# A change to a kernel

A Trainium2 kernel in raw Bass. Each change is traced through the code before it is run; then its result is given, and at the end why.

## The inputs

From the reference program:

~~~python
kernel_name = 'mk_adaln_d1_jaxref_r8_8ffec9'
~~~

The reference program's inputs, by name, type and shape:

~~~text
L0_attn_hidden_states: float32 [2, 512, 256]
L0_attn_Wq: float32 [2048, 256]
L0_attn_Wk: float32 [512, 256]
L0_attn_Wv: float32 [512, 256]
L0_attn_Wo: float32 [256, 2048]
L0_ffn_gate_w: float32 [8, 256]
L0_ffn_w1: float32 [704, 256]
L0_ffn_w3: float32 [704, 256]
L0_ffn_w2: float32 [256, 704]
L0_ffn_a1: float32 [8, 16, 256]
L0_ffn_b1: float32 [8, 704, 16]
L0_ffn_a3: float32 [8, 16, 256]
L0_ffn_b3: float32 [8, 704, 16]
L0_ffn_a2: float32 [8, 16, 704]
L0_ffn_b2: float32 [8, 256, 16]
L0_c: float32 [2, 256]
L0_wmod: float32 [256, 1536]
~~~

## The kernel

This version passes the check below. Parts that the changes do not touch are left out, as marked.

~~~python
from contextlib import ExitStack
import numpy as np
import concourse.bass as bass
from concourse import mybir
F32 = mybir.dt.float32
F16 = mybir.dt.float16
I32 = mybir.dt.int32
ALU = mybir.AluOpType
ACT = mybir.ActivationFunctionType
AX = mybir.AxisListType
P = 128
B, S, D = 2, 512, 256
H, KVH, HD = 32, 8, 64
HW = HD // 2
F, E, R = 704, 8, 16
T = S // P
DK = D // P
# ... lines 18 to 21 left out
FT = -(-F // P)
# ... lines 23 to 26 left out
ROW_OFF = [896, 1024, 512, 0]
# ... lines 28 to 33 left out
FULL = F // P
FW = (FULL + 1) * P
HALF = F - FULL * P
# ... lines 37 to 44 left out
CHUNK_OF = {c: i for i, c in enumerate(CHUNKS)}
# ... lines 46 to 77 left out
def wait(eng, sem, value):
    if value < 1:
        return
    eng.wait_ge(sem, value)
def wait_apart(eng, sem, value, passed):
    wait(eng, sem, value)
    eng.sem_inc(passed, 1)
def block_kernel(nc, x, chunks, cos, sin, cT, wmod, gateT, out, spill):
    ctx = ExitStack()
    with ctx:
        def sb(name, shape, dt=F32):
            return ctx.enter_context(nc.sbuf_tensor(name, shape, dt))
        def sem(name):
            return ctx.enter_context(nc.semaphore(name))
        ps = ctx.enter_context(nc.psum_tensor("ps", [P, 8, 512], F32))
        S_BANK, PT_BANK, PV_BANK, MISC_BANK = 0, 2, 5, 6
        xs = sb("xs", [P, B * T, D])
        hT = sb("hT", [P, DK, S])
        hT_h, hT_l = (sb(f"hT_{k}", [P, B, DK, S], F16) for k in "hl")
        acc = sb("acc", [P, T, D])
        w_h, w_l = (sb(f"w_{k}", [P, N_CHUNKS, 512], F16) for k in "hl")
        wst = sb("wst", [P, WSLOTS, 512])
        gate_sb = sb("gate_sb", [P, DK, E])
        ident = sb("ident", [P, P])
        gates = sb("gates", [P, 2 * B, D])
        modT = sb("modT", [P, 12, B])
        c_sb = sb("c_sb", [P, DK, B])
        c_e = sb("c_e", [P, DK, B])
        c_s = sb("c_s", [P, DK, B])
        stats = sb("stats", [P, B * T, 6])
        mv = sb("mv", [P, B * T, 2])
        ve = sb("ve", [P, B * T])
        sd = sb("sd", [P, B * T])
        rstd = sb("rstd", [P, B * T])
        nrt = sb("nrt", [P, B * T])
        g_sign = sb("g_sign", [P, 4, B])
        g_abs = sb("g_abs", [P, 4, B])
# ... lines 115 to 120 stand in the diff
        qT = at_sb("qT", [P, 2 * G, S], F16)
        kT_h = at_sb("kT_h", [P, 2, 4, S], F16)
        kT_l = at_sb("kT_l", [P, 2, 4, S], F16)
        cos_sb = at_sb("cos_sb", [P, S])
        sin_sb = at_sb("sin_sb", [P, S])
        raw = at_sb("raw", [P, 2, 2, S])
        rot = at_sb("rot", [P, 2, 2, S])
        rot16 = at_sb("rot16", [P, 2, 2, 2, S], F16)
        prob = at_sb("prob", [P, 2, PROBS])
        ph = at_sb("ph", [P, 2, PROBS], F16)
        pl = at_sb("pl", [P, 2, PROBS], F16)
        vh = at_sb("vh", [P, 2, T, 4, HD + 1], F16)
        vl = at_sb("vl", [P, 2, T, 4, HD], F16)
        causal = at_sb("causal", [P, S])
        least = at_sb("least", [P, 2, T])
        rsum = at_sb("rsum", [P, T])
        on = at_sb("on", [P, 2, T, 2 * HD])
# ... lines 138 to 144 stand in the diff
        av = sb("av", [P, 2, 2, S])
        pr = sb("pr", [P, 2, S])
        tm_h, tm_l = (sb(f"tm_{k}", [P, B, 4, S], F16) for k in "hl")
        gsum_h, gsum_l = (sb(f"gsum_{k}", [P, FT, S], F16) for k in "hl")
        gsum = sb("gsum", [P, 2, S])
        uT = sb("uT", [P, 2, S])
        maskT1 = sb("maskT1", [P, 5, S])
        tm1 = sb("tm1", [P, 4, S])
        av_h, av_l = (sb(f"av_{k}", [P, 2, 2, S], F16) for k in "hl")
        u_h, u_l = (sb(f"u_{k}", [P, S], F16) for k in "hl")
        def over(t, shape):
            flat = t[tuple([slice(None)] * len(t.shape))]
# ... lines 157 to 160 left out
            n = int(np.prod(shape[1:]))
# ... lines 162 to 167 left out
        def chunk_space(t, at, shape):
            flat = t[:, at:N_CHUNKS, :].rearrange("p a b -> p (a b)").bitcast(F32)[:, 0:shape[1] * shape[2]]
# ... lines 170 to 172 left out
        xn = over(prob, [P, T, D])
        xn2 = chunk_space(w_l, FFN_CHUNK, [P, T, D])
        xn_f = over(wst, [P, B * T, D])
        def ffn_cols(t, at, n):
            return t[:, FFN_CHUNK:N_CHUNKS, :].rearrange("p a b -> p (a b)")[:, at:at + n]
        w13_h, w13_l = (ffn_cols(t, 0, 2 * DK * FULL * P).rearrange("p (c k f) -> p c k f", c=2, k=DK) for t in (w_h, w_l))
        w13e_h, w13e_l = (ffn_cols(t, 2 * DK * FULL * P, DK * P).rearrange("p (k f) -> p k f", k=DK) for t in (w_h, w_l))
        b13_h, b13_l = (ffn_cols(t, 2 * DK * F, 2 * FW).rearrange("p (c f) -> p c f", c=2) for t in (w_h, w_l))
        a13_h, a13_l = (ffn_cols(t, 2 * DK * F + 2 * FW, 2 * DK * P).rearrange("p (c k f) -> p c k f", c=2, k=DK)
                        for t in (w_h, w_l))
        def late_cols(t, at, shape):
            flat = t[:, 0:LATE_CHUNKS, :].rearrange("p a b -> p (a b)")[:, at:at + shape[0] * shape[1]]
            return flat.rearrange("p (a b) -> p a b", a=shape[0])
        a2_h, a2_l = (late_cols(t, 0, [FT, P]) for t in (w_h, w_l))
        w2_h, w2_l = (late_cols(t, FT * P, [FT, D]) for t in (w_h, w_l))
        b2_h, b2_l = (late_cols(t, FT * (P + D), [1, D])[:, 0, :] for t in (w_h, w_l))
# ... lines 189 to 193 left out
        ld_x, ld_x1, ld_c, ld_mod, ld_mod2, ld_rope, ld_ffn, ld_late = (
            sem(f"ld_{k}") for k in ("x", "x1", "c", "mod", "mod2", "rope", "ffn", "late"))
        ld_w = [sem(f"ld_chunk{i}") for i in range(WSLOTS)]
        k_ones, s_const = sem("k_ones"), sem("s_const")
        c_exp, c_one, c_rec, c_silu = (sem(f"c_{k}") for k in ("exp", "one", "rec", "silu"))
        mod_mm, mod_sb, mod_add = sem("mod_mm"), sem("mod_sb"), sem("mod_add")
        ln_stat, ln_aggr, ln_eps, ln_sqrt, ln_rec = (sem(f"ln_{k}") for k in ("stat", "aggr", "eps", "sqrt", "rec"))
        ln_n1, ln_rstd, xn_ready, xnT_mm, hT_ready, hh_ready = (
            sem(k) for k in ("ln_n1", "ln_rstd", "xn_ready", "xnT_mm", "hT_ready", "hh_ready"))
        hl_first, hl_second = sem("hl_first"), sem("hl_second")
# ... lines 204 to 209 stand in the diff
        rot_pool, rot_dve, rot_high, low_pool, low_dve = (
            sem(k) for k in ("rot_pool", "rot_dve", "rot_high", "low_pool", "low_dve"))
        rope_dcos, rope_dsub = sem("rope_dcos"), sem("rope_dsub")
        high_first, low_first, k_first = (sem(k) for k in ("high_first", "low_first", "k_first"))
        q_first = [sem(f"q_first{i}") for i in range(2)]
        spilled, q_landed, k_landed = ([sem(f"{k}{i}") for i in range(2)] for k in ("spilled", "q_landed", "k_landed"))
        s_done, maxed, exp_done, pt_done, ph_ready, pl_ready, pv_done = (
            sem(k) for k in ("s_done", "maxed", "exp_done", "pt_done", "ph_ready", "pl_ready", "pv_done"))
        rsum_ready, normed, onh_ready, onl_ready = (sem(k) for k in ("rsum_ready", "normed", "onh_ready", "onl_ready"))
        oT_landed = [sem(f"oT_landed{i}") for i in range(8)]
        op_done, op_added = sem("op_done"), sem("op_added")
        dve_passed, sp_passed = sem("dve_passed"), sem("sp_passed")
        res_mul, res_add, r_mul, r_add = sem("res_mul"), sem("res_add"), sem("r_mul"), sem("r_add")
        fs = {k: sem("f_" + k) for k in (
            "h2", "gate_mm", "lg", "v1", "eq", "rv", "fi", "oh1", "mk2", "v2", "eq2", "rv2", "fi2", "oh2",
            "dv", "ex", "den", "w1", "w2", "wide", "dwide", "mT_mm", "mT", "t_mm", "tm", "tmh", "tml", "tmd_l", "tmd_dve",
            "h2h", "h2l", "h_mm", "silu", "p", "a", "ah", "al", "al_last", "g", "g_last", "gh", "oh_d", "m_mean", "gl", "d_mm", "z_mm", "zm", "u", "uh", "ul",
            "w2_mm", "o_mm", "og", "o")}
        stored = sem("stored")
# ... lines 229 to 237 left out
        def lowered(eng, it):
            if it == 0:
                eng.wait_ge(low_first, 2)
            elif it == 1:
# ... lines 242 to 246 left out
        def query_half(eng, part, c, head):
            at = part * HD + c * HW
            by_head(eng, qT[at:at + HW, head, :], 1, part, c, head).then_inc(q_first[head], 16)
        @block.sync
        def _(sp):
# ... lines 252 to 259 left out
            def fetch_item(it):
# ... lines 261 to 263 left out
                if kind == "q":
                    wait(sp, s_done, 12 * (n - 1))
                    first = 2 if it == 1 else 0
                    at = q_slot(n, 0)
                    sp.dma_start(qT[:, at + first:at + G, :], rows[:, first:]).then_inc(q_landed[n % 2], 16)
                else:
                    wait(sp, s_done, 48 * (n - 1))
                    first = 1 if it == 0 else 0
                    for at in (0, HD):
                        sp.dma_start(kT_h[at:at + HD, n % 2, first:, :], rows[0:HD, first:]).then_inc(k_landed[n % 2], 16)
# ... lines 274 to 293 left out
            sp.dma_start(gate_sb[:, :, :], gateT).then_inc(ld_ffn, 16)
            for c in range(2):
                sp.wait_ge(high_first, c + 1)
                for at in (0, HD):
                    by_head(sp, kT_h[at + c * HW:at + (c + 1) * HW, 0, 0, :], 0, 0, c, 0).then_inc(k_first, 16)
# ... lines 299 to 340 left out
        def _(pe):
# ... lines 342 to 349 left out
            def modulation_products(chs, bank):
                for ch in chs:
                    for k in range(DK):
                        mm = pe.matmul(ps[:, bank, 2 * ch:2 * ch + 2], wm[:, ch // 4, k, ch % 4 * P:(ch % 4 + 1) * P],
# ... lines 354 to 360 left out
            def transpose_rows(k, bank, buf, done, count):
                for t in range(T):
                    if k == 0:
                        pe.wait_ge(xn_ready, count + t + 1)
                    mm = pe.transpose(ps[:, bank, t * P:(t + 1) * P], buf[:, t, k * P:(k + 1) * P], ident[:, :])
                mm.then_inc(done, 1)
# ... lines 367 to 369 left out
            def mm3(o, lh, ll, rh, rl, first, last):
                pe.matmul(o, lh, rh, start=first, stop=False)
                pe.matmul(o, lh, rl, start=False, stop=False)
                return pe.matmul(o, ll, rh, start=False, stop=last)
            def project(step):
# ... lines 375 to 398 left out
                if kind == "v":
                    t = 2 * part + s
                    c = slice(t * P, (t + 1) * P)
                    for k in range(DK):
                        w = slice(k * 256, (k + 1) * 256)
                        mm = mm3(ps[:, bank, s * 256:(s + 1) * 256], hT_h[:, b, k, c], hT_l[:, b, k, c],
                                 w_h[:, ch, w], w_l[:, ch, w], k == 0, k == DK - 1)
                else:
                    w = slice(s * 256 + part * P, s * 256 + (part + 1) * P)
                    mm = mm3(ps[:, bank, :], w_h[:, ch, w], w_l[:, ch, w], hT_h[:, b, s, :], hT_l[:, b, s, :],
                             s == 0, s == DK - 1)
                if s == 1:
                    mm.then_inc(proj_done, 1)
            def scores(m, f):
# ... lines 413 to 428 left out
                for qt in FILLS[f]:
# ... lines 430 to 433 left out
                    mm = pe.matmul(ps[:, bank, off:off + w], qT[:, q_slot(u, j), c], kT_l[:, sg % 2, kv, 0:w],
                                   start=False, stop=True)
                    off += w
                mm.then_inc(s_done, 1)
            def transpose_probs(m):
# ... lines 439 to 442 left out
                for i, qt in enumerate((3, 2, 0, 1)):
# ... lines 444 to 446 left out
                    for kt in range(qt + 1):
                        c = ROW_OFF[qt] + kt * P
                        mm = pe.transpose(ps[:, PT_BANK + c // 512, c % 512:c % 512 + P], prob[:, m % 2, c:c + P], ident[:, :])
                    if i in (0, 3):
                        mm.then_inc(pt_done, 1)
            def values(m):
# ... lines 453 to 465 left out
                for qt in range(T):
                    at = qt * (HD + 1)
                    for kt in range(qt + 1):
                        c = ROW_OFF[qt] + kt * P
                        first, last = kt == 0, kt == qt
                        pe.matmul(ps[:, PV_BANK, at:at + HD + 1], ph[:, m % 2, c:c + P], vh[:, sg % 2, kt, kv, :],
                                  start=first, stop=False)
                        pe.matmul(ps[:, PV_BANK, at:at + HD], ph[:, m % 2, c:c + P], vl[:, sg % 2, kt, kv, :],
                                  start=False, stop=False)
                        mm = pe.matmul(ps[:, PV_BANK, at:at + HD + 1], pl[:, m % 2, c:c + P], vh[:, sg % 2, kt, kv, :],
                                       start=False, stop=last)
                mm.then_inc(pv_done, 1)
            def output(w, t, bank):
# ... lines 479 to 483 left out
                for i in range(4):
                    p = 4 * w + i
                    ch, at = CHUNK_OF["o", p % 16 // 2], p % 2 * D
                    c = slice(t * P, (t + 1) * P)
                    mm = mm3(ps[:, bank, 0:D], oT[:, 0, p % 8, c], oT[:, 1, p % 8, c],
                             w_h[:, ch, at:at + D], w_l[:, ch, at:at + D], i == 0, i == 3)
                mm.then_inc(op_done, 1)
# ... lines 491 to 498 left out
            modulation_products((6, 7), 1)
            project(19)
            modulation((8, 9), 1)
            def gates_transposed(i, bank):
                pe.wait_ge(g_wide, i + 1)
                for c in range(2 * B):
# ... lines 505 to 519 stand in the diff
                if n == HEADS - 2:
                    pe.wait_ge(op_added, (n - 10) // 2)
                    output(W - 1, 2, out_bank(n))
                if 0 <= n + 1 < HEADS:
                    transpose_probs(n + 1)
                if n == HEADS - 1:
                    pe.wait_ge(fs["lg"], 1)
# ... lines 527 to 536 left out
                    transpose_rows(XN2_AT.index(n), PV_BANK, xn2, xnT_mm, T)
                if n in GATES_AT:
                    pe.wait_ge(normed, n + 1)
                    gates_transposed(GATES_AT.index(n), PV_BANK)
                if n == 55:
                    pe.wait_ge(raw_out, RAW_COUNT[-1])
# ... lines 543 to 549 stand in the diff
                if n >= 10 and n % 2 == 0 and n < HEADS - 2:
                    if out_bank(n) == PV_BANK:
                        pe.wait_ge(normed, n + 1)
                    else:
                        pe.wait_ge(op_added, (n - 10) // 2)
                        if n == LATE_OUT[0]:
                            pe.wait_ge(fs["h2h"], DK)
# ... lines 557 to 564 left out
            def mask_transposes(b, which):
                for i in which:
                    if i < 2:
                        pe.wait_ge(fs["wide"], 2 * b + i + 1)
                    else:
                        pe.wait_ge(fs[("dwide", "w1", "w2")[i - 2]], b + 1)
                    if b == 1:
                        if i == 0:
                            pe.wait_ge(fs["p"], 2 * (FT - 2))
                        elif i == 3:
                            pe.wait_ge(fs["tm"], 8)
                        else:
                            pe.wait_ge(fs["mT"], 5 + i)
                    elif i == 0:
                        pe.wait_ge(pl_ready, 2 * HEADS)
                    elif i == 1:
                        pe.wait_ge(normed, HEADS)
# ... lines 582 to 589 stand in the diff
                for c in cs:
                    if b == 0:
                        pe.wait_ge(pl_ready, 2 * HEADS)
                    elif c == 0:
                        pe.wait_ge(fs["mT"], 8)
                    else:
                        pe.wait_ge(fs["tm"], 6)
                    for k in range(DK):
                        mm = mm3(ps[:, 3 if b == 1 else 2 + c, :], a13_h[:, c, k, :], a13_l[:, c, k, :],
                                 hT_h[:, b, k, :], hT_l[:, b, k, :], k == 0, k == DK - 1)
                    mm.then_inc(fs["t_mm"], 1)
            def h_base(b, f):
# ... lines 602 to 606 left out
                elif i == 1:
# ... lines 608 to 612 left out
                if f < 2:
                    pe.wait_ge(fs["h2l"], 2 * (b + 1))
                fc = slice(f * P, (f + 1) * P)
                if f == FULL:
                    for k in range(DK):
                        mm3(ps[:, bank, :], w13e_h[:, k, :], w13e_l[:, k, :], hT_h[:, b, k, :], hT_l[:, b, k, :], k == 0, False)
                else:
                    for c in range(2):
                        for k in range(DK):
                            mm3(ps[:, bank + c, :], w13_h[:, c, k, fc], w13_l[:, c, k, fc],
                                hT_h[:, b, k, :], hT_l[:, b, k, :], k == 0, False)
            def h_lora(b, f):
# ... lines 625 to 629 left out
                fc = slice(f * P, (f + 1) * P)
                for c in range(2):
                    mm = mm3(ps[:, bank + (c if f < FULL else 0), :], b13_h[:, c, fc], b13_l[:, c, fc],
                             tm_h[:, b, c, :], tm_l[:, b, c, :], False, f < FULL or c == 1)
                    mm.then_inc(fs["h_mm"], 1)
            def h_second(b, f):
# ... lines 636 to 638 left out
                if f == 0:
                    pe.wait_ge(fs["tmh"], 4 * b + 4)
                    pe.wait_ge(fs["tmd_l"], 2 * b + 1)
                    pe.wait_ge(fs["tmd_dve"], 1)
                fc = slice(f * P, (f + 1) * P)
                for c in range(2):
                    o = ps[:, bank + (c if f < FULL else 0), :]
                    for l, r in ((b13_h, tm_h), (b13_h, tm_l), (b13_l, tm_h)):
                        mm = pe.matmul(o, l[:, c, fc], r[:, b, 2 + c, :], start=False, stop=(l is b13_l),
# ... lines 648 to 654 stand in the diff
                    else:
                        pe.wait_ge(fs["al"], 2 * i + s + 1)
# ... lines 657 to 671 stand in the diff
            def w2_products(b, tiles):
                for f in tiles:
                    for t in range(T):
                        w2_product(b, t, f)
            def b2_product(b, t):
                at, c = t % 2 * D, slice(t * P, (t + 1) * P)
                pe.wait_ge(fs["ul"], 1 if b == 0 else 2 + t // 2)
                for l, r in ((u_h, b2_h), (u_h, b2_l), (u_l, b2_h)):
                    mm = pe.matmul(ps[:, 6 + t // 2, at:at + D], l[:, c], r, start=False, stop=(l is u_l),
                                   skip_group_check=True)
                if t % 2 == 1:
                    mm.then_inc(fs["o_mm"], 1)
# ... lines 684 to 697 left out
            for b in range(B):
                for f in range(FT):
# ... lines 700 to 707 left out
                    elif b == 0:
# ... lines 709 to 724 left out
                    elif b > 0:
# ... lines 726 to 753 left out
        def _(act):
# ... lines 755 to 770 left out
            def second_high(k):
                act.wait_ge(hT_ready, DK + k + 1)
                act.activation(hT_h[:, 1, k, :], hT[:, k, :], ACT.Copy).then_inc(hh_ready, 1)
            def chunk_high(i):
                act.wait_ge(ld_w[i % WSLOTS], 16 * (i // WSLOTS + 1))
                act.activation(w_h[:, i, :], wst[:, i % WSLOTS, :], ACT.Copy).then_inc(wh_ready, 1)
            def late_high(i):
                act.wait_ge(ld_late, 16 * LATE_CHUNKS)
                act.wait_ge(proj_done, len(TILES))
                act.activation(w_h[:, i, :], late_stage(i), ACT.Copy).then_inc(late_h, 1)
            def rotated_high(it):
# ... lines 782 to 788 left out
                act.activation(rot_h[:, it % 2, :, :], rot[:, it % 2, :, :], ACT.Copy).then_inc(rot_high, 1)
            def tile_out(i):
# ... lines 791 to 793 left out
                if kind == "v":
                    if part == 0:
                        wait(act, pv_done, 16 * (n - 1))
                    act.activation(vh[:, n % 2, 2 * part:2 * part + 2, :, 0:HD],
                                   ps[:, bank, :].rearrange("p (t h c) -> p t h c", t=2, h=4), ACT.Copy).then_inc(vh_ready, 1)
                else:
                    if part == 0:
                        rotated(act, it - 2)
                    act.activation(raw[:, it % 2, part, :], ps[:, bank, :], ACT.Copy).then_inc(raw_out, 1)
            def exps(m, qts):
                for qt in qts:
                    act.wait_ge(maxed, 3 * m + (2, 3, 2, 1)[qt])
                    c = slice(ROW_OFF[qt], ROW_OFF[qt] + (qt + 1) * P)
                    act.activation(prob[:, m % 2, c], prob[:, m % 2, c], ACT.Exp, bias=least[:, m % 2, qt:qt + 1],
                                   scale=-1.0).then_inc(exp_done, 1)
            def probs_high(m, part):
# ... lines 810 to 812 left out
                act.activation(ph[:, m % 2, c], ps[:, PT_BANK:PT_BANK + 3, :].rearrange("p a b -> p (a b)")[:, c],
                               ACT.Copy, scale=PROB_SCALE).then_inc(ph_ready, 1)
            def output_high(p):
# ... lines 816 to 818 left out
                act.activation(on_h[:, p % 2, :, :], on[:, p % 2, :, :], ACT.Copy).then_inc(onh_ready, 1)
            def first_high(it, c):
                act.wait_ge((rope_dsub, rot_dve)[c], it + 1)
                act.activation(rot_h[:, it, c, :], rot[:, it, c, :], ACT.Copy).then_inc(high_first, 1)
# ... lines 823 to 841 left out
            for i in range(6, 10):
                tile_out(i)
            def weights_exp(b):
                act.wait_ge(fs["dv"], b + 1)
                act.activation(fs1[:, 4, :], fs1[:, 3, :], ACT.Exp).then_inc(fs["ex"], 1)
            def choice_wide(b, i):
# ... lines 848 to 854 stand in the diff
                if b > 0:
# ... lines 856 to 862 stand in the diff
                act.activation((gwide, gwide2)[i].rearrange("p (b k) d -> p b k d", b=B),
                               g_abs[:, 2 * i:2 * i + 2, :].rearrange("p k b -> p b k").unsqueeze(3).broadcast_to([P, B, 2, P]),
                               ACT.Copy).then_inc(g_wide, 1)
            def gates_out(i, bank):
                act.wait_ge(g_mm, i + 1)
                act.activation(gates[:, 2 * i:2 * i + 2, :].rearrange("p a d -> p (a d)"), ps[:, bank, :],
                               ACT.Copy).then_inc(g_ready, 1)
            def modulate_ffn(b, bank0, ks=range(DK)):
                for k in ks:
# ... lines 872 to 874 left out
                    else:
                        act.wait_ge(fs["gate_mm"], 1)
                        act.wait_ge(fs["h2l"], DK)
                    act.activation(hT[:, k, :], ps[:, bank0 + k, :], ACT.Identity, bias=modT[:, 6 + k, b:b + 1],
                                   scale=modT[:, 8 + k, b:b + 1]).then_inc(fs["h2"], 1)
                    act.activation(hT_h[:, b, k, :], ps[:, bank0 + k, :], ACT.Identity, bias=modT[:, 6 + k, b:b + 1],
                                   scale=modT[:, 8 + k, b:b + 1]).then_inc(fs["h2h"], 1)
            for n in range(FIRST_PERIOD, HEADS):
# ... lines 883 to 890 left out
                elif 0 <= n + 2 < HEADS:
# ... lines 892 to 902 left out
                    modulate(1, XN2_AT.index(n), PV_BANK)
                if n - 1 in XN2_AT:
                    second_high(XN2_AT.index(n - 1))
                if n + 1 in GATES_AT:
                    gates_wide(GATES_AT.index(n + 1))
                if n in GATES_AT:
# ... lines 909 to 914 stand in the diff
                    tile_out(i)
            def tm_high(b, which=range(4)):
                for i in which:
                    act.wait_ge(fs["tm"], 4 * b + tm_place(b, i) + 1)
                    act.activation(tm_h[:, b, i, :], tm[b][:, i, :], ACT.Copy).then_inc(fs["tmh"], 1)
            def masks_out(b, which):
                for i in which:
                    act.wait_ge(fs["mT_mm"], 5 * b + i + 1)
                    bank = 3 if b == 1 else 4 + i % 2
                    act.activation(maskT[b][:, i, :], ps[:, bank, :], ACT.Copy).then_inc(fs["mT"], 1)
# ... lines 925 to 928 left out
            def products_high(i, s):
                m = min(P, F - i % FT * P)
# ... lines 931 to 934 left out
                act.activation(av_h[0:m, i % 2, s, :], av[0:m, i % 2, s, :], ACT.Copy).then_inc(fs["ah"], 1)
            def sums_high(i):
                m = min(P, F - i % FT * P)
# ... lines 938 to 943 left out
                act.activation(gsum_h[0:m, i % FT, :], gsum[0:m, i % 2, :], ACT.Copy).then_inc(fs["gh"], 1)
            def lora_sum_high(b):
                for h in range(b + 1):
# ... lines 947 to 949 left out
                    c = slice(h * S // 2, S if b == 0 else (h + 1) * S // 2)
                    act.activation(u_h[:, c], uT[:, 1, c], ACT.Copy).then_inc(fs["uh"], 1)
            def silu(i, s):
                bank, half = 2 * (i % 2), i % FT == FULL
                act.wait_ge(fs["h_mm"] if s == 0 else fs["d_mm"], 2 * i + 1 + half)
                wait(act, fs["p"], 2 * i + s - 1)
                if half:
                    act.activation(sil[HALF:P, s, :], ps[0:HALF, bank, :], ACT.Silu).then_inc(fs["silu"], 1)
# ... lines 958 to 1011 left out
        def _(dve):
# ... lines 1013 to 1042 left out
            def normalise(b, rnd, buf, ts=range(T)):
                dve.wait_ge(ln_rstd, rnd * B + b + 1)
                for t in ts:
                    i = b * T + t
                    dve.tensor_scalar(buf[:, t, :], xs[:, i, :], mv[:, i, 0:1], rstd[:, i:i + 1],
                                      ALU.subtract, ALU.mult).then_inc(xn_ready, 1)
# ... lines 1049 to 1066 left out
            for k in range(DK):
# ... lines 1068 to 1070 left out
                dve.tensor_tensor(hT_l[:, 0, k, :], hT[:, k, :], hT_h[:, 0, k, :], ALU.subtract).then_inc(hl_first, 1)
            normalise(1, 0, xn2)
            def rope_products(it, bank0):
# ... lines 1074 to 1076 left out
                for o, table, done in ((rot, cos_sb, rope_dcos), (raw, sin_sb, direct_out)):
                    dve.tensor_tensor(o[:, it % 2, :, :], ps[:, bank0:bank0 + 2, :],
                                      table[:, :].unsqueeze(1).broadcast_to([P, 2, S]), ALU.mult).then_inc(done, 1)
# ... lines 1080 to 1087 left out
            def value_low(i):
# ... lines 1089 to 1091 left out
                dve.tensor_tensor(vl[:, n % 2, 2 * part:2 * part + 2, :, :],
                                  ps[:, bank, :].rearrange("p (t h c) -> p t h c", t=2, h=4),
                                  vh[:, n % 2, 2 * part:2 * part + 2, :, 0:HD], ALU.subtract).then_inc(vl_ready, 1)
# ... lines 1095 to 1098 left out
            for c in range(2):
                dve.wait_ge(high_first, 3 + c)
                dve.tensor_tensor(rot_l[:, 1, c, :], rot[:, 1, c, :], rot_h[:, 1, c, :], ALU.subtract).then_inc(low_dve, 1)
# ... lines 1102 to 1105 left out
            modulation_out(1, slice(4, 10), 1, 8)
            def row_max(m, f):
# ... lines 1108 to 1112 left out
                for qt in FILLS[f]:
                    w = (qt + 1) * P
                    at = ROW_OFF[qt]
                    ins = dve.tensor_tensor_reduce(prob[:, m % 2, at:at + w], ps[:, bank, off:off + w], causal[:, S - w:S],
# ... lines 1117 to 1119 left out
            def probs_low(m, part):
                dve.wait_ge(ph_ready, 2 * m + part + 1)
                c = PARTS[part]
                dve.scalar_tensor_tensor(out=pl[:, m % 2, c],
                                         in0=ps[:, PT_BANK:PT_BANK + 3, :].rearrange("p a b -> p (a b)")[:, c],
                                         scalar=PROB_SCALE, in1=ph[:, m % 2, c], op0=ALU.mult, op1=ALU.subtract)\
                   .then_inc(pl_ready, 1)
            def norm(m):
                dve.wait_ge(pv_done, m + 1)
                o = ps[:, PV_BANK, 0:T * (HD + 1)].rearrange("p (t c) -> p t c", c=HD + 1)
                dve.reciprocal(rsum[:, :].unsqueeze(2), o[:, :, HD:HD + 1]).then_inc(rsum_ready, 1)
# ... lines 1131 to 1133 left out
                dve.tensor_tensor(on[:, p % 2, :, half * HD:(half + 1) * HD], o[:, :, 0:HD],
                                  rsum[:, :].unsqueeze(2).broadcast_to([P, T, HD]), ALU.mult).then_inc(normed, 1)
            def logits_out(b):
                dve.wait_ge(fs["gate_mm"], b + 1)
                dve.tensor_copy(fsm[:, 0, :, :].rearrange("p t e -> p (t e)"), ps[:, 6, 0:T * E]).then_inc(fs["lg"], 1)
            def op_add(w, t, bank):
                dve.wait_ge(op_done, 4 * w + t + 1)
                if w % 4 == 0:
                    if w > 0:
                        dve.wait_ge(res_add, t + 1)
                    dve.tensor_copy(acc[:, t, :], ps[:, bank, 0:D]).then_inc(op_added, 1)
                else:
                    dve.wait_ge(op_added, 4 * w + t - 3)
                    dve.tensor_tensor(acc[:, t, :], ps[:, bank, 0:D], acc[:, t, :], ALU.add).then_inc(op_added, 1)
            for n in range(FIRST_PERIOD, HEADS):
# ... lines 1149 to 1161 left out
                    if TILES[i][0] == "v" and tile_period(i) + 1 == n:
                        value_low(i)
                if n == -2:
                    modulation_out(2, slice(10, 12), PV_BANK)
                if n in (41, 43, 45, 47):
                    dve.wait_ge(res_add, (n - 39) // 2)
# ... lines 1168 to 1173 stand in the diff
                    logits_out(0)
            W = HEADS // 8 - 1
            def one(i):
                return fsm[:, i, :, :]
            def col(i):
                return fs1[:, i, :].unsqueeze(2).broadcast_to([P, T, E])
            revb = rev[:, :].unsqueeze(1).broadcast_to([P, T, E])
            def first_max(k, logits, oh, vmax, names, scratch):
                s_v, s_eq, s_rv, s_fi, s_oh = names
                dve.tensor_reduce(fs1[:, vmax, :], one(logits), AX.X, ALU.max).then_inc(fs[s_v], 1)
# ... lines 1184 to 1188 left out
                dve.tensor_reduce(fs1[:, vmax + 8, :], one(scratch + 1), AX.X, ALU.max).then_inc(fs[s_fi], 1)
# ... lines 1190 to 1201 left out
            def second_choice(b):
                k = b + 1
                first_max(k, 2, 3, 1, ("v2", "eq2", "rv2", "fi2", "oh2"), 6)
                dve.tensor_tensor(fs1[:, 3, :], fs1[:, 1, :], fs1[:, 0, :], ALU.subtract).then_inc(fs["dv"], 1)
            def choices_difference(b):
                dve.wait_ge(fs["oh2"], b + 1)
                dve.tensor_tensor(one(2), one(3), one(1), ALU.subtract).then_inc(fs["oh_d"], 1)
            def weights(b):
                k = b + 1
                dve.wait_ge(fs["ex"], k)
                dve.tensor_scalar(fs1[:, 5, :], fs1[:, 4, :], 1.0, None, ALU.add).then_inc(fs["den"], 1)
                dve.wait_ge(fs["den"], 3 * b + 1)
                dve.reciprocal(fs1[:, 6, :], fs1[:, 5, :]).then_inc(fs["den"], 1)
                dve.wait_ge(fs["den"], 3 * b + 2)
                dve.tensor_tensor(fs1[:, 7, :], fs1[:, 4, :], fs1[:, 6, :], ALU.mult).then_inc(fs["den"], 1)
# ... lines 1217 to 1220 left out
            def mask_input_low(b, i):
                dve.wait_ge(fs["tmh"], 4 * b + tm_place(b, i) + 1)
                dve.tensor_tensor(tm_l[:, b, i, :], tm[b][:, i, :], tm_h[:, b, i, :], ALU.subtract).then_inc(fs["tml"], 1)
# ... lines 1224 to 1239 left out
            dve.tensor_tensor(tm_l[:, 0, 3, :], tm[0][:, 3, :], tm_h[:, 0, 3, :], ALU.subtract).then_inc(fs["tmd_dve"], 1)
            def input_low(k):
                dve.wait_ge(fs["h2h"], DK + k + 1)
                dve.tensor_tensor(hT_l[:, 1, k, :], hT[:, k, :], hT_h[:, 1, k, :], ALU.subtract).then_inc(fs["h2l"], 1)
            def activation_product(b, f, s):
                m, i = min(P, F - f * P), b * FT + f
# ... lines 1246 to 1248 left out
                if f == FULL:
                    dve.tensor_tensor(pr[0:m, s, :], ps[HALF:P, bank, :], sil[HALF:P, s, :], ALU.mult).then_inc(fs["p"], 1)
# ... lines 1251 to 1254 left out
                wait(dve, fs["al"], q - 3)
                if f == 0:
                    dve.wait_ge(fs["mT"], 5 * (b + 1))
                dve.tensor_tensor(av[0:m, i % 2, s, :], pr[0:m, s, :], maskT[b][0:m, 3 + s, :], ALU.mult).then_inc(fs["a"], 1)
            def products_low_last():
                i = B * FT - 1
                m = F - (FT - 1) * P
                dve.wait_ge(fs["gl"], i - 1)
# ... lines 1263 to 1269 stand in the diff
                    c = slice(h * S // 2, S if b == 0 else (h + 1) * S // 2)
                    dve.wait_ge(fs["uh"], b + h + 1)
                    dve.tensor_tensor(u_l[:, c], uT[:, 1, c], u_h[:, c], ALU.subtract).then_inc(fs["ul"], 1)
            def lora_sum(b):
                dve.wait_ge(fs["z_mm"], 2 * FT * (b + 1) - 1)
                if b > 0:
# ... lines 1276 to 1278 left out
                for h in range(b + 1):
                    c = slice(h * S // 2, S if b == 0 else (h + 1) * S // 2)
# ... lines 1281 to 1283 left out
            def store_sum(b, halves=range(2)):
                gb = gates[:, B + b, :].unsqueeze(1).broadcast_to([P, 2, D])
# ... lines 1286 to 1293 left out
            for b in range(B):
                for f in range(FT):
# ... lines 1296 to 1314 left out
                    elif f == 1:
                        lora_sum_low(0)
                    elif f in (3, 4):
# ... lines 1318 to 1328 left out
                    elif f == 0:
# ... lines 1330 to 1335 left out
        def _(pool):
            pool.memset(ident[:, :], 0.0).then_inc(k_ones, 1)
# ... lines 1338 to 1340 left out
            for e in range(E):
                pool.memset(rev[:, e:e + 1], float(E - e)).then_inc(k_ones, 1)
# ... lines 1343 to 1351 left out
            def chunk_low(i):
                pool.wait_ge(wh_ready, i + 1)
                pool.tensor_tensor(w_l[:, i, :], wst[:, i % WSLOTS, :], w_h[:, i, :], ALU.subtract).then_inc(wl_ready, 1)
            def late_low(i):
                pool.wait_ge(late_h, i + 1)
                pool.tensor_tensor(w_l[:, i, :], late_stage(i), w_h[:, i, :], ALU.subtract).then_inc(late_l, 1)
            def rope_products(it):
                pool.wait_ge(raw_out, 2 * (it - DIRECT) + 2)
                lowered(pool, it - 2)
                for o, table, done in ((rot, cos_sb, rope_cos), (raw, sin_sb, rope_sin)):
                    pool.tensor_tensor(o[:, it % 2, :, :], raw[:, it % 2, :, :],
                                       table[:, :].unsqueeze(1).broadcast_to([P, 2, S]), ALU.mult).then_inc(done, 1)
# ... lines 1364 to 1412 left out
            def normalise(b, t):
                i = b * T + t
                pool.wait_ge(ln_rstd, B + b + 1)
                pool.tensor_scalar(xn_f[:, i, :], xs[:, i, :], mv[:, i, 0:1], rstd[:, i:i + 1],
                                   ALU.subtract, ALU.mult).then_inc(xn_ready, 1)
# ... lines 1418 to 1422 left out
            def low(out, value, high, done):
                pool.tensor_tensor(out, value, high, ALU.subtract).then_inc(fs[done], 1)
            def input_low(k):
                pool.wait_ge(fs["h2h"], k + 1)
                low(hT_l[:, 0, k, :], hT[:, k, :], hT_h[:, 0, k, :], "h2l")
            def difference_low(b, i):
                pool.wait_ge(fs["tmh"], 4 * b + tm_place(b, i) + 1)
                low(tm_l[:, b, i, :], tm[b][:, i, :], tm_h[:, b, i, :], "tmd_l")
# ... lines 1431 to 1447 left out
            def first_low(it, c):
                pool.wait_ge(high_first, 2 * it + c + 1)
                pool.tensor_tensor(rot_l[:, it, c, :], rot[:, it, c, :], rot_h[:, it, c, :], ALU.subtract).then_inc(low_first, 1)
# ... lines 1451 to 1461 left out
            for n in range(FIRST_PERIOD, HEADS + 1):
                for i, at in enumerate(GATES_AT):
                    if n == at - 4:
                        gate_sign(i)
                    if n == at - 3:
                        gate_size(i)
                if n - 2 in XN2_AT:
                    k = XN2_AT.index(n - 2)
                    pool.wait_ge(hh_ready, DK + k + 1)
                    pool.tensor_tensor(hT_l[:, 1, k, :], hT[:, k, :], hT_h[:, 1, k, :], ALU.subtract).then_inc(hl_second, 1)
# ... lines 1472 to 1479 left out
                if n - 1 in SPLIT_AT[6:]:
                    chunk_low(SPLIT_AT.index(n - 1))
                for it in range(DIRECT, len(ITEMS)):
                    if ITEM_AT[it] + 1 == n:
                        rope_products(it)
                if LATE_SPLIT < n <= LATE_SPLIT + LATE_CHUNKS:
# ... lines 1486 to 1491 stand in the diff
                    pool.wait_ge(wl_ready, N_CHUNKS)
                    normalise(0, 2 * n - 106)
                    normalise(0, 2 * n - 105)
                if n in (57, 58):
                    input_low(n - 57)
            residual_second(0)
            residual_second(1)
# ... lines 1499 to 1509 stand in the diff
                wait(pool, fs["gl"], i - 1)
                pool.tensor_tensor(gsum[0:m, i % 2, :], av[0:m, i % 2, 0, :], av[0:m, i % 2, 1, :], ALU.add).then_inc(fs["g"], 1)
# ... lines 1512 to 1518 stand in the diff
                    products_low(i, 1)
                    if i == 0:
                        inverse_root(1)
                    sums(i)
                if i > 0 and i != FT:
                    sums_low(i - 1)
# ... lines 1525 to 1529 left out
def kernel(L0_attn_hidden_states, L0_attn_Wq, L0_attn_Wk, L0_attn_Wv, L0_attn_Wo, L0_ffn_gate_w, L0_ffn_w1,
# ... lines 1531 to 1533 left out
    def con(a):
        return np.ascontiguousarray(a)
    def by_width(a):
        a = np.asarray(a)
        return con(a.T.reshape(-1, P, a.shape[0]).transpose(1, 0, 2))
    def halves(a):
        a = a.reshape(4, 2, HW, D).transpose(3, 1, 2, 0).reshape(DK, P, 2 * P)
        return a.transpose(1, 0, 2).reshape(P, 512)
    wq = np.asarray(L0_attn_Wq).reshape(KVH, G, HD, D)
    wk = np.asarray(L0_attn_Wk).reshape(2, 4, HD, D)
    wv = np.asarray(L0_attn_Wv).reshape(2, 4 * HD, D)
    wo = np.asarray(L0_attn_Wo).T.reshape(H // 4, 2, P, D).transpose(0, 2, 1, 3).reshape(H // 4, P, 512)
    of = {"q": lambda i: halves(wq[i]), "k": lambda i: halves(wk[i]), "o": lambda i: wo[i],
          "v": lambda i: by_width(wv[i]).reshape(P, 512)}
    a1, a3, a2 = (np.asarray(v) for v in (L0_ffn_a1, L0_ffn_a3, L0_ffn_a2))
    b1, b3, b2 = (con(np.asarray(v).transpose(0, 2, 1).reshape(E * R, -1)) for v in (L0_ffn_b1, L0_ffn_b3, L0_ffn_b2))
    w1, w3 = by_width(L0_ffn_w1), by_width(L0_ffn_w3)
    full = lambda w: w[:, :, :FULL * P].reshape(P, -1)
    last = np.concatenate([w1[:, :, FULL * P:], w3[:, :, FULL * P:]], axis=2).reshape(P, -1)
    b1, b3 = np.pad(b1, ((0, 0), (0, FW - F))), np.insert(b3, [FULL * P] * HALF, 0.0, axis=1)
    ffn = np.concatenate([full(w1), full(w3), last, b1, b3,
# ... lines 1555 to 1561 stand in the diff
    inv = (np.float32(1.0) / np.float32(10000.0) ** (np.arange(0, HD, 2, dtype=np.float32) / np.float32(HD)))
    ang = np.arange(S, dtype=np.float32)[:, None] * inv.astype(np.float32)[None, :]
    c1, s1 = np.cos(ang).astype(np.float32), np.sin(ang).astype(np.float32)
    by_dim = lambda a: con(np.repeat(a.T, 4, axis=0))
    arrays = {
        "x": con(L0_attn_hidden_states), "chunks": chunks, "cos": by_dim(c1), "sin": by_dim(s1),
        "cT": by_width(L0_c), "wmod": con(np.asarray(L0_wmod).reshape(DK, P, 6 * D).transpose(1, 0, 2)),
        "gateT": by_width(L0_ffn_gate_w),
# ... lines 1570 to 1572 left out
    args.append(nc.dram_tensor("out", (B, S, D), F32, kind="ExternalOutput").ap())
    spill = nc.dram_tensor("spill", (len(ITEMS), 4 * P, S), F16, kind="Internal").ap()
# ... lines 1575 to 1577 left out
~~~

## The check

Each version is built for the chip and then run in the instruction-level simulator with its race detector on. The run must end, and the outputs must be finite and agree with the reference within bounds. A version can fail by a data race, a semaphore race, a deadlock, NaN or inf, wrong values, a read of memory that it has not written, or a refusal by the build. The simulator fills memory that was never written with NaN and refuses most reads of bytes that still belong to an earlier tile.

## Change 1, to the kernel above

~~~diff
--- before.py
+++ after.py
@@ -115,6 +115,8 @@
         fsm = sb("fsm", [P, 8, T, E])
         fs1 = sb("fs1", [P, 12, T])
         rev = sb("rev", [P, E])
+        ident16 = sb("ident16", [P, P], F16)
+        gate_h, gate_l = (sb(f"gate_{k}", [P, DK, E], F16) for k in "hl")
         attention_buffers = ExitStack()
         def at_sb(name, shape, dt=F32):
             return attention_buffers.enter_context(nc.sbuf_tensor(name, shape, dt))
@@ -138,7 +140,8 @@
         on_h, on_l = (at_sb(f"on_{k}", [P, 2, T, 2 * HD], F16) for k in "hl")
         oT = at_sb("oT", [P, 2, 8, S], F16)
         attention_buffers.close()
-        wide = sb("wide", [P, 5, T, P])
+        wide = sb("wide", [P, 2, T, P])
+        wide16 = sb("wide16", [P, 3, T, P], F16)
         maskT0 = sb("maskT0", [P, 5, S])
         tm0 = sb("tm0", [P, 4, S])
         sil = sb("sil", [P, 2, S])
@@ -204,6 +207,7 @@
         g_s, g_a, g_m, g_wide, g_mm, g_ready = (sem(f"g_{k}") for k in ("s", "a", "m", "wide", "mm", "ready"))
         wh_ready, wl_ready = sem("wh_ready"), sem("wl_ready")
         late_h, late_l = sem("late_h"), sem("late_l")
+        ident_ready, gate_high, gate_low = sem("ident_ready"), sem("gate_high"), sem("gate_low")
         proj_done, raw_out, direct_out, vh_ready, vl_ready = (
             sem(k) for k in ("proj_done", "raw_out", "direct_out", "vh_ready", "vl_ready"))
         rope_cos, rope_sin, rope_sub = sem("rope_cos"), sem("rope_sin"), sem("rope_sub")
@@ -505,15 +509,14 @@
                     mm = pe.transpose(ps[:, bank, c * P:(c + 1) * P], (gwide, gwide2)[i][:, c, :], ident[:, :])
                 mm.then_inc(g_mm, 1)
             def gate_logits(b):
-                pe.wait_ge(fs["h2"], 2 * (b + 1))
-                if b == 0:
-                    pe.wait_ge(fs["h2h"], 2)
-                else:
-                    pe.wait_ge(fs["h2h"], 2 * B)
+                pe.wait_ge(fs["h2h"], 2 * (b + 1))
+                pe.wait_ge(fs["h2l"], 2 * (b + 1))
+                pe.wait_ge(gate_low, 1)
                 for t in range(T):
+                    c = slice(t * P, (t + 1) * P)
                     for k in range(DK):
-                        mm = pe.matmul(ps[:, 6, t * E:(t + 1) * E], hT[:, k, t * P:(t + 1) * P], gate_sb[:, k, :],
-                                       start=(k == 0), stop=(k == DK - 1))
+                        mm = mm3(ps[:, 6, t * E:(t + 1) * E], hT_h[:, b, k, c], hT_l[:, b, k, c], gate_h[:, k, :], gate_l[:, k, :],
+                                 k == 0, k == DK - 1)
                 mm.then_inc(fs["gate_mm"], 1)
             W = HEADS // 8 - 1
             for n in range(FIRST_PERIOD, HEADS):
@@ -543,7 +546,6 @@
                     transpose_rows(0, 6, xn_f[:, 0:T], xnT_mm, B * T)
                     transpose_rows(1, 7, xn_f[:, 0:T], xnT_mm, B * T)
                 if n == 60:
-                    pe.wait_ge(ld_ffn, 16)
                     gate_logits(0)
                 if n + 3 < HEADS:
                     scores(n + 3, 0)
@@ -582,8 +584,13 @@
                     else:
                         pe.wait_ge(fs["mT"], i - 1)
                     bank = 3 if b == 1 else 4 + i % 2
+                    pe.wait_ge(ident_ready, 1)
                     for t in range(T):
-                        mm = pe.transpose(ps[:, bank, t * P:(t + 1) * P], wide[:, i, t, :], ident[:, :])
+                        o = ps[:, bank, t * P:(t + 1) * P]
+                        if i < 3:
+                            mm = pe.matmul(o, wide16[:, i, t, :], ident16[:, :], start=True, stop=True)
+                        else:
+                            mm = pe.transpose(o, wide[:, i - 3, t, :], ident[:, :])
                     mm.then_inc(fs["mT_mm"], 1)
             def lora_inputs(b, cs):
                 pe.wait_ge(fs["h2l"], 2 * (b + 1))
@@ -648,7 +655,7 @@
                                        skip_group_check=True)
                     mm.then_inc(fs["d_mm"], 1)
             def z_product(b, f):
-                m, i = min(P, F - f * P), b * FT + f
+                i = b * FT + f
                 for s in range(2):
                     if i == B * FT - 1 and s == 1:
                         pe.wait_ge(fs["al_last"], 1)
@@ -657,15 +664,19 @@
                     if f == 0 and s == 0:
                         pe.wait_ge(late_l, LATE_CHUNKS)
                         pe.wait_ge(fs["mT"] if b == 0 else fs["zm"], 5 if b == 0 else 2)
-                    mm = mm3(ps[:, 4 + s, :], a2_h[0:m, f, :], a2_l[0:m, f, :], av_h[0:m, i % 2, s, :], av_l[0:m, i % 2, s, :],
-                             f == 0, f == FT - 1)
+                    if f == FULL:
+                        for l in (a2_h, a2_l):
+                            mm = pe.matmul(ps[:, 4 + s, :], l[:, f, :], av_h[:, i % 2, s, :], start=False, stop=(l is a2_l))
+                    else:
+                        mm = mm3(ps[:, 4 + s, :], a2_h[:, f, :], a2_l[:, f, :], av_h[:, i % 2, s, :], av_l[:, i % 2, s, :],
+                                 f == 0, False)
                     mm.then_inc(fs["z_mm"], 1)
             def w2_product(b, t, f):
-                m, at = min(P, F - f * P), t % 2 * D
+                at = t % 2 * D
                 pe.wait_ge(fs["gl"], b * FT + f + 1)
                 c = slice(t * P, (t + 1) * P)
-                for l, r in ((gsum_h, w2_h), (gsum_h, w2_l), (gsum_l, w2_h)):
-                    mm = pe.matmul(ps[:, 6 + t // 2, at:at + D], l[0:m, f, c], r[0:m, f, :],
+                for l, r in ((gsum_h, w2_h), (gsum_h, w2_l), (gsum_l, w2_h))[:2 if f == FULL else 3]:
+                    mm = pe.matmul(ps[:, 6 + t // 2, at:at + D], l[:, f, c], r[:, f, :],
                                    start=(t % 2 == 0 and f == 0 and l is gsum_h and r is w2_h), stop=False, skip_group_check=True)
                 if f == FT - 1:
                     mm.then_inc(fs["w2_mm"], 1)
@@ -848,7 +859,7 @@
                 if b > 0:
                     act.wait_ge(fs["mT_mm"], 5)
                 act.wait_ge(fs[("oh1", "oh2", "oh_d")[i]], b + 1)
-                act.activation(wide[:, i, :, :].rearrange("p t (e r) -> p t e r", r=R),
+                act.activation(wide16[:, i, :, :].rearrange("p t (e r) -> p t e r", r=R),
                                fsm[:, (1, 3, 2)[i], :, :].unsqueeze(3).broadcast_to([P, T, E, R]), ACT.Copy, scale=LORA_SCALE)\
                    .then_inc(fs["wide" if i < 2 else "dwide"], 1)
             def weights_wide(b):
@@ -856,7 +867,7 @@
                     act.wait_ge(fs["mT_mm"], 5)
                 for i, name in enumerate(("w1", "w2")):
                     act.wait_ge(fs["den"], 3 * b + 2 + i)
-                    act.activation(wide[:, 3 + i, :, :], fs1[:, 6 + i, :].unsqueeze(2).broadcast_to([P, T, P]), ACT.Copy)\
+                    act.activation(wide[:, i, :, :], fs1[:, 6 + i, :].unsqueeze(2).broadcast_to([P, T, P]), ACT.Copy)\
                        .then_inc(fs[name], 1)
             def gates_wide(i):
                 act.wait_ge(g_m, i + 1)
@@ -909,6 +920,9 @@
                     gates_out(GATES_AT.index(n), PV_BANK)
                 if LATE_SPLIT <= n < LATE_SPLIT + LATE_CHUNKS:
                     late_high(n - LATE_SPLIT)
+                if n == 50:
+                    act.wait_ge(ld_ffn, 16)
+                    act.activation(gate_h[:, :, :], gate_sb[:, :, :], ACT.Copy).then_inc(gate_high, 1)
                 if n in (56, 57):
                     modulate_ffn(0, 6, (n - 56,))
                 for i in ended[1:]:
@@ -1168,6 +1182,8 @@
                     row_stats((n - 41) // 2)
                 if n == 48:
                     row_sums(0, 1)
+                if n == 49:
+                    dve.tensor_copy(ident16[:, :], ident[:, :]).then_inc(ident_ready, 1)
                 if 0 <= n + 1 < HEADS:
                     probs_low(n + 1, 1)
                 if n == 61:
@@ -1263,7 +1279,7 @@
                 dve.wait_ge(fs["a"], 2 * i + 2)
                 dve.tensor_tensor(gsum[0:m, i % 2, :], av[0:m, i % 2, 0, :], av[0:m, i % 2, 1, :], ALU.add).then_inc(fs["g_last"], 1)
                 dve.wait_ge(fs["ah"], 2 * i + 2)
-                dve.tensor_tensor(av_l[0:m, i % 2, 1, :], av[0:m, i % 2, 1, :], av_h[0:m, i % 2, 1, :], ALU.subtract)\
+                dve.tensor_tensor(av_h[HALF:P, i % 2, 1, :], av[0:m, i % 2, 1, :], av_h[0:m, i % 2, 1, :], ALU.subtract)\
                    .then_inc(fs["al_last"], 1)
             def lora_sum_low(b):
                 for h in range(b + 1):
@@ -1486,6 +1502,9 @@
                     late_low(n - LATE_SPLIT - 1)
                 if n in RESIDUAL_AT:
                     residual_first(RESIDUAL_AT.index(n))
+                if n == 51:
+                    pool.wait_ge(gate_high, 1)
+                    pool.tensor_tensor(gate_l[:, :, :], gate_sb[:, :, :], gate_h[:, :, :], ALU.subtract).then_inc(gate_low, 1)
                 if n == 52:
                     inverse_root(0)
                 if n in (53, 54):
@@ -1499,11 +1518,17 @@
             difference_low(0, 2)
             residual_second(2)
             residual_second(3)
+            def low_place(high, low, i):
+                return high[HALF:P] if i % FT == FULL else low[:, :]
             def products_low(i, s):
                 m = min(P, F - i % FT * P)
+                if i % FT == FULL and s == 0:
+                    pool.wait_ge(fs["gl"], i - 1)
+                if i == FT and s == 0:
+                    pool.wait_ge(fs["gl"], FT)
                 pool.wait_ge(fs["ah"], 2 * i + s + 1)
                 wait(pool, fs["z_mm"], 2 * i + s - 3)
-                low(av_l[0:m, i % 2, s, :], av[0:m, i % 2, s, :], av_h[0:m, i % 2, s, :], "al")
+                low(low_place(av_h, av_l, i)[:, i % 2, s, :], av[0:m, i % 2, s, :], av_h[0:m, i % 2, s, :], "al")
             def sums(i):
                 m = min(P, F - i % FT * P)
                 pool.wait_ge(fs["a"], 2 * i + 2)
@@ -1512,7 +1537,13 @@
             def sums_low(i):
                 m = min(P, F - i % FT * P)
                 pool.wait_ge(fs["gh"], i + 1)
-                low(gsum_l[0:m, i % FT, :], gsum[0:m, i % 2, :], gsum_h[0:m, i % FT, :], "gl")
+                if i % FT == FULL - 1:
+                    pool.wait_ge(fs["al"], 2 * i + 4 if i < FT else 2 * i + 3)
+                if i == FULL:
+                    pool.wait_ge(fs["tmd_l"], 3)
+                elif i == B * FT - 1:
+                    pool.wait_ge(fs["gl"], i)
+                low(low_place(gsum_h, gsum_l, i)[:, i % FT, :], gsum[0:m, i % 2, :], gsum_h[0:m, i % FT, :], "gl")
             for i in range(B * FT):
                 products_low(i, 0)
                 if i < B * FT - 1:
@@ -1555,7 +1586,7 @@
                           by_width(a1.reshape(E * R, D)).reshape(P, -1), by_width(a3.reshape(E * R, D)).reshape(P, -1)], axis=1)
     ffn = np.pad(ffn, ((0, 0), (0, 512 * FFN_CHUNKS - FFN_COLS)))
     def by_tile(a):
-        return by_width(np.pad(a, ((0, 0), (0, FT * P - F)))).reshape(P, -1)
+        return by_width(np.concatenate([a, a[:, FULL * P:]], axis=1)).reshape(P, -1)
     late = np.concatenate([by_tile(a2.reshape(E * R, F)), by_tile(np.asarray(L0_ffn_w2)), b2], axis=1)
     ffn, late = (a.reshape(P, -1, 512).transpose(1, 0, 2) for a in (ffn, late))
     chunks = con(np.concatenate([np.stack([of[kind](i) for kind, i in CHUNKS]), ffn, late]))
~~~

### Trace

1. Hunks in order.
   - New `ident16`, `gate_h`, `gate_l` are allocated in the permanent area.
   - `wide` shrinks to 2 slots. `wide16` (3 slots, fp16) is added, so later overlay buffers move.
   - Semaphores `ident_ready`, `gate_high`, `gate_low` are added.
   - `gate_logits`: split fp16 products into bank 6, with new waits. The PE `ld_ffn` wait goes.
   - `mask_transposes`: i<3 becomes a matmul by `ident16`; i≥3 reads `wide[:, i - 3]`.
   - `z_product` and `w2_product`: full 128 rows. Tile 5 takes its low half from partitions 64-127 of `av_h`/`gsum_h`.
   - `choice_wide` writes `wide16`; `weights_wide` writes `wide[:, i]`.
   - ACT n==50 writes `gate_h`; DVE n==49 writes `ident16`; Pool n==51 writes `gate_l`.
   - `products_low_last`, `products_low` and `sums_low`: new places and new waits on `gl`, `al`, `tmd_l`.
   - Host: `by_tile` repeats the last 64 columns instead of padding zeros.

2. Host shapes. F=704, so FT=6, FULL=5, HALF=64. `np.concatenate([a, a[:, FULL * P:]], axis=1)` gives 704+64=768 columns, the same as the padded width. Tile 5 holds rows 640..703 on partitions 0-63 and again on 64-127. Chunk layout is unchanged. `late_high` and `late_low` convert all 128 partitions, so `a2_h[:, 5, :]` and `w2_h[:, 5, :]` are fully written.

3. Arithmetic of tile 5. The moving operand holds high over low. With a2_h this gives hh+hl, and with a2_l it gives lh+ll. The old three products plus one tiny term result. For w2, `[:2 if f == FULL else 3]` keeps (gsum_h,w2_h) and (gsum_h,w2_l), which is the same sum. The z flags still work: mm3 at f==0 starts, others do not, and the last matmul stops with `l is a2_l`.

4. Who writes `av_h[64:128]` before PE reads it? i=5 is slot 1: Pool `products_low(5,0)` and `(5,1)` write it and bring `al` to 11 and 12. PE waits `al >= 2*i+s+1`, that is 11 and 12. For i=11, s=0 is Pool with al=23 and s=1 is DVE with `al_last`; PE waits exactly these. All are covered.

5. Is the slot free before that write? Slot 1 last held i=3. Pool waits `z_mm >= 2*5+0-3 = 7`, which is z(3,0), and 8 for s=1. The earlier Pool read of `av_h[64:128, 1]` in `products_low(3, s)` is behind `gl >= 4`. For i=11, `gl >= 10` and z_mm 19. DVE s=1 has `gl >= 10` and `ah >= 24`; the ACT write behind ah 24 overwrites what z(9,1) reads. Its wait stands in lines 931 to 934, left out; the partition half does not change which semaphore it needs.

6. Can the new Pool self-waits be met? By iteration 4 `sums_low(3)` has run, so gl=4 before `products_low(5,0)`. `sums_low(4)` wants al 12 and comes after `products_low(5,1)`: 12. `sums_low(10)` wants 2*10+3=23; at iteration 11 only s=0 is done, and 22+1=23. i==FT wants gl 6, needing `sums_low(5)` before iteration 6. The skip `i != FT` shows it is issued elsewhere, in lines 1525 to 1529, left out. The same lines hold what makes `tmd_l` 3; `h_second` waits `2*b+1`=3 for b=1, so three increments exist, but their position against `sums_low(5)` is unseen.

7. Is a Pool output on 64-127 with inputs on 0-63 sound? The Trainium skill (GPSIMD Engine Reference) warns that consecutive Pool instructions are no barrier between cores. The shifted outputs are read only by PE after `al`/`gl`. Pool accesses that touch the same upper bytes are separated by the gl 4, gl 10, gl 6 and al waits, and `sums_low(11)` waits gl 11. Both DVE inputs in `products_low_last` start at partition 0, so no cross-quadrant input pair arises.

8. Overlay shift. Old `wide` was 10240 bytes; now 4096+3072=7168, so everything from `maskT0` on moves down 3072 bytes. Taking G=4 and PROBS=1280: `wide16` 4096-7168 lies in qT (0-8192). `tm0` 17408-25600 lies over kT and the start of cos. `sil` 25600-29696 lies over cos, sin and raw. `tm_h` 41984-50176 lies over rot and rot16; `tm_l` up to 58368 over rot16 and prob. `gsum` 70656-74752 lies over pl and vh.
   Which are live late? cos, sin are finished once the last q item is rotated, long before; raw and rot, which also stage the late chunks, only after the last `late_low`. prob is last read by the head 63 transposes, and the first mask work waits `pl_ready, 2 * HEADS`. ph, pl, vh are read by the last `values`; `gsum_h` and `gsum` are written after h and d matmuls that follow them on PE, whose matmuls complete in order. No newly exposed pair appears. The space peak falls.

9. First write of `wide16`: ACT after `oh1`. Scores of head 63 still read qT after period 60, but `first_max` stands after the DVE loop, so `row_max(63)` has already waited `s_done`. This is ordered.

10. Gate split. `gate_h` on ACT waits `ld_ffn` 16, the DMA's full increment. Pool waits `gate_high`, PE waits `gate_low`. b=0: h2h 2 from n=56,57 and h2l 2 from Pool n=57,58, before PE n=60. Dropping h2 is harmless: hT is no longer read by PE, and h2h also closes ACT's bank 6 reads. hT is rewritten for b=1 only after `h2l, DK`, so Pool's read is closed. DVE's h2l increments need h2h 3 or more, which lies behind that same wait, so h2l ≥ 2 has a single meaning.

11. b=1: PE now waits h2l 4, from DVE `input_low`. If DVE issued `logits_out(1)` before those, it would hang. Both calls stand in left-out lines. This remains the main unseen risk; nothing printed shows the bad order.

12. Gate precision. h keeps about 22 bits and gate low parts round near 3e-8; over 256 terms that is likely around 1e-6. A top-2 flip needs a near tie.

13. Masks. `ident16` is copied on DVE at n=49 from `ident`; DVE by then follows ACT and PE work that used `ident` (transposes behind `ph_ready`). PE waits `ident_ready`. One-hots times `LORA_SCALE` are exact in fp16 if that scale is a short binary number (its value is not printed). Both operands are fp16, and the output is fp32 PSUM. Each start clears bank bits only; nothing accumulates there. `choice_wide` and `weights_wide` indices match the reads 0,1,2 and i-3.

14. `low_place` indexes the tensor with one slice and then four; the shape is [64,2,2,S], then [64,S], equal to the inputs.

15. Forecast: a pass. The riskiest new access is the low half written into `av_h[64:128]`, closed by `pe.wait_ge(fs["al"], 2 * i + s + 1)` together with `wait(pool, fs["z_mm"], 2 * i + s - 3)`. The residual risk is a hang from the unseen DVE order at b=1 or from `tmd_l` 3, then a semaphore or data race on Pool.

Verdict before the run: it passes the check (chance of passing: 80 in 100).

### Result

The version passed the check. It also gave the right result on a Trainium2 chip.

## Why change 1 passed

A near version failed with a data race:

~~~text
RaceCondition: Serialization hazard (Pool instruction with Q7 core 4 writing SBUF partitions 64-79 then Pool instruction with Q7 core 0 writing SBUF partitions 64-79): the earlier instruction is Pool instruction #260 and engine Pool is only synchronized with Pool instructions through #256 when the current instruction issues; two Q7 cores both reading, or both writing, the same 16 SBUF partitions at the same time can corrupt data and hang the Pool engine (seen on trn2 hardware). Make the Pool engine wait for the earlier instruction's completion before it issues the current one.
Earlier instruction:
[cut]
~~~

From that version to this one:

~~~diff
--- before.py
+++ after.py
@@ -1523,4 +1523,8 @@
             def products_low(i, s):
                 m = min(P, F - i % FT * P)
+                if i % FT == FULL and s == 0:
+                    pool.wait_ge(fs["gl"], i - 1)
+                if i == FT and s == 0:
+                    pool.wait_ge(fs["gl"], FT)
                 pool.wait_ge(fs["ah"], 2 * i + s + 1)
                 wait(pool, fs["z_mm"], 2 * i + s - 3)
@@ -1534,4 +1538,10 @@
                 m = min(P, F - i % FT * P)
                 pool.wait_ge(fs["gh"], i + 1)
+                if i % FT == FULL - 1:
+                    pool.wait_ge(fs["al"], 2 * i + 4 if i < FT else 2 * i + 3)
+                if i == FULL:
+                    pool.wait_ge(fs["tmd_l"], 3)
+                elif i == B * FT - 1:
+                    pool.wait_ge(fs["gl"], i)
                 low(low_place(gsum_h, gsum_l, i)[:, i % FT, :], gsum[0:m, i % 2, :], gsum_h[0:m, i % FT, :], "gl")
             for i in range(B * FT):
~~~

The place most likely to break is the shifted write on Pool. `low_place` gives tile 5 the output `high[HALF:P]`, which starts at partition 64. By the settled core rule, core 0 then writes 64-79, while in a full 128-partition instruction core 4 does. The deciding rule is in the message: two cores both reading, or both writing, the same 16 partitions at once can corrupt data and hang Pool, so Pool must wait for the earlier instruction. The GPSIMD page adds that consecutive Pool instructions are no barrier between cores.

The differing lines are those waits, at each change of placement. `products_low(5, 0)` waits `gl` 4, so `sums_low(3)` is done. The full `sums_low(4)` waits `al` 12, for `products_low(5, 1)`. `sums_low(5)` waits `tmd_l` 3, likely for difference work in left-out lines. `products_low(6, 0)` waits `gl` 6. The second round uses `gl` 10, `al` 23 and `gl` 11.

Without them the near version stopped with core 4, then core 0, writing 64-79, and Pool synchronised only through #256 while #260 was open. The pair is not named; it is likely a full low instruction followed by `products_low(5, 0)`, whose own waits are for `ah` 11 and `z_mm` 7.

In the kernel before the change these outputs started at partition 0, so each core kept its own partitions.

The trace in hindsight. The forecast was right. Step 7 decided it, with step 6 showing that the new waits can be met.

Step 7 has a wrong criterion: "Pool accesses that touch the same upper bytes are separated". The accesses, both reads or both writes, need share only partitions. `sums_low(10)` uses slot 4 of `gsum_l` and `gsum_h` and slot 0 of `gsum`; `sums_low(11)` writes `gsum_h` slot 5. They share no upper bytes, yet `gl` 11 is needed because the core serving 64-79 changes.

Steps 5, 6, 11 and 13 rested partly on left-out lines: the ACT wait, the place of `tmd_l`, the DVE order for b=1, and `LORA_SCALE`. The pass settles the hang doubts and the values for the check's inputs.

To carry over. When a Pool instruction's output moves to another start partition, list its Pool neighbours on both sides. Check for a completion wait or an explicit drain wherever a different Q7 core serves the same 16 partitions and both instructions read them or both write them, even if no bytes are shared.
